# A change to a kernel

A Trainium2 kernel in raw Bass. Each change is traced through the code before it is run; then its result is given, and at the end why.

## The inputs

From the reference program:

~~~python
kernel_name = 'mk_seq_preln_d1_jaxref_r4_9e9750'
~~~

The reference program's inputs, by name, type and shape:

~~~text
L0_attn_X: float32 [2, 2048, 256]
L0_attn_Wq: float32 [256, 256]
L0_attn_Wv: float32 [256, 256]
L0_attn_q_norm_w: float32 [16, 16]
L0_attn_v_norm_w: float32 [16, 16]
L0_ffn_Wg: float32 [256, 32]
L0_ffn_W1: float32 [32, 256, 128]
L0_ffn_W2: float32 [32, 128, 256]
L0_ffn_W3: float32 [32, 256, 128]
L0_ffn_Ws1: float32 [256, 256]
L0_ffn_Ws2: float32 [256, 256]
L0_ffn_Ws3: float32 [256, 256]
~~~

## The kernel

This version passes the check below. Parts that the changes do not touch are left out, as marked.

~~~python
from contextlib import ExitStack
import concourse.bass as bass
from concourse import mybir
F32 = mybir.dt.float32
BF16 = mybir.dt.bfloat16
I32 = mybir.dt.int32
U32 = mybir.dt.uint32
ALU = mybir.AluOpType
ACT = mybir.ActivationFunctionType
AX_X = mybir.AxisListType.X
P = 128
LN_EPS = 1e-5
RMS_EPS = 1e-8
TOP_K = 4
# ... lines 15 to 20 left out
def pipelined(eng, n, unroll, lead, depth, step, before_loop=None):
    def peeled(i):
        def tile_of(skew):
            return Tile(i - skew, (i - skew) % 4, i // unroll) if 0 <= i - skew < n else None
        step(tile_of)
    def looped(r, k):
        def tile_of(skew):
            return Tile(r * unroll + (k - skew), (k - skew) % unroll if unroll == 4 else (k - skew) % 2, r)
        step(tile_of)
    assert lead % unroll == 0 and n % unroll == 0
    for i in range(lead):
        peeled(i)
    if before_loop is not None:
        before_loop()
    with eng.Fori(lead // unroll, n // unroll) as r:
        for k in range(unroll):
            looped(r, k)
    for i in range(n, n + depth):
        peeled(i)
def wait(eng, sem, count, most=None):
    if isinstance(count, int):
        if count <= 0:
            return
        if most is not None:
            count = min(count, most)
    eng.wait_ge(sem, count)
def wait_at_ends(eng, sem, count, most=None):
    if isinstance(count, int):
        wait(eng, sem, count, most)
def build(nc, X, Wq, Wv, q_norm_w, v_norm_w, Wg, W1, W2, W3, Ws1, Ws2, Ws3, out):
    B, L, D = X.shape
    H, d = q_norm_w.shape
    E = Wg.shape[1]
    F = W1.shape[2]
    FS = Ws1.shape[1]
    T = B * L
    NT = T // P
    NTB = L // P
    KC = D // P
# ... lines 60 to 64 left out
    NJ = PAIRS // P + E
# ... lines 66 to 71 left out
    with ctx:
# ... lines 73 to 90 left out
        ident = sb("ident", [P, P])
        tri = sb("tri", [P, P])
        keep = sb("keep", [P, NT + 2])
        wqc = sb("wqc", [P, KC])
        wvc = sb("wvc", [P, KC])
        wg = sb("wg", [P, KC, E])
# ... lines 97 to 99 left out
        head_mask = sb("head_mask", [P, KC, P])
        tri_bf = sb("tri_bf", [P, P], BF16)
        ones_bf = sb("ones_bf", [P, P], BF16)
        eidx_i = sb("eidx_i", [P, NJ // 4], I32)
        eidx = sb("eidx", [P, NJ // 4])
        ebase = sb("ebase", [P, E])
        pair_i = sb("pair_i", [P, NT * TOP_K], I32)
        pair_all = sb("pair_all", [P, NT, TOP_K])
        st = sb("st", [P, 6])
        mv1 = sb("mv1", [P, 2, 2])
        rs1 = sb("rs1", [P, 2])
        st2 = sb("st2", [P, 6])
        mv2 = sb("mv2", [P, 2, 2])
        rs2 = sb("rs2", [P, 2])
        ss = sb("ss", [P, 2, 2 * H])
# ... lines 115 to 125 left out
        w_raw = sb("w_raw", [P, KC * P])
        w_bd = sb("w_bd", [P, 2, KC * P])
        lg = sb("lg", [P, 2, E])
        m8 = sb("m8", [P, 8])
        nmx = sb("nmx", [P, 2])
        ex = sb("ex", [P, 2, E])
        se = sb("se", [P, 2])
        rin = sb("rin", [P, 1])
        prob = sb("prob", [P, E])
        t8 = sb("t8", [P, 8])
        ix = sb("ix", [P, 8], U32)
        ixf = sb("ixf", [P, TOP_K])
        oh = sb("oh", [P, TOP_K, E])
        ohr = sb("ohr", [P, TOP_K, E])
        mask = sb("mask", [P, 2, E], BF16)
        mcum = sb("mcum", [P, 2, E], BF16)
        rk = sb("rk", [P, E])
        place = sb("place", [P, E])
        pos = sb("pos", [P, TOP_K])
        posi = sb("posi", [P, 2, TOP_K], I32)
        pid = sb("pid", [P, 2, TOP_K])
        posi_all = sb("posi_all", [P, NT, TOP_K], I32)
        wts = sb("wts", [P, NT, TOP_K])
# ... lines 149 to 155 left out
        sq = part(512)
        qm = part(512).rearrange("p (r g l) -> p r g l", r=2, g=2)
        qn = part(512).rearrange("p (b c) -> p b c", b=2)
        qT = part(256).rearrange("p (g l) -> p g l", g=2)
        vp = part(2 * NP_ * 3 * d).rearrange("p (b n k e) -> p b n k e", b=2, n=NP_, k=3)
        xn = part(512).rearrange("p (b c) -> p b c", b=2)
        xnT = part(512).rearrange("p (b g m) -> p b g m", b=2, g=2)
        oT = part(512).rearrange("p (b g l) -> p b g l", b=2, g=2)
        xn2 = part(512).rearrange("p (b c) -> p b c", b=2)
        x2T = part(512).rearrange("p (b g l) -> p b g l", b=2, g=2)
        wqv = part(KC * 512).rearrange("p (k c) -> p k c", k=KC)
# ... lines 167 to 209 left out
        pT0, pT1, pQV, pO = pb("pT0"), pb("pT1"), pb("pQV"), pb("pO")
        pS = [pb(f"pS{j}") for j in range(4)]
# ... lines 212 to 220 left out
        S = {n: sem(n) for n in names}
        stored = [sem(f"stored{b}") for b in range(2)]
        scattered = [sem(f"scattered{b}") for b in range(2)]
# ... lines 224 to 228 left out
        lead_a = 8
        POOL_CONSTS = 27
        def settled(eng, sem, count):
            wait(eng, sem, count)
            if not isinstance(count, int):
                eng.sem_inc(passed[eng.engine], 1)
        block = ctx.enter_context(nc.Block())
        @block.sync
        def _(sp):
            sp.dma_start(xall[:, 0:lead_a, :], x_tiles[:, 0:lead_a, :]).then_inc(S["x_first"], 16)
# ... lines 239 to 244 left out
            sp.dma_start(wg[:], Wg.rearrange("(k p) e -> p k e", p=P)).then_inc(S["wg_in"], 16)
            sp.dma_start(xall[:, lead_a:NT, :], x_tiles[:, lead_a:NT, :]).then_inc(S["x_rest"], 16)
# ... lines 247 to 255 left out
            def step(tile_of):
                if (a := tile_of(3)) is not None:
                    wait(sp, S["xn2_done"], a.t + 1)
                    sp.dma_start(xn2_rows.rearrange("(t p) c -> t p c", p=P)[bass.ds(a.t, 1)].rearrange("a p c -> (a p) c"),
                                 xn2[:, a.b, :]).then_inc(stored[a.b], 16)
            pipelined(sp, NT, 2, lead_a, 5, step)
            sp.wait_ge(S["o_ps"], NT)
            sp.wait_ge(S["ot_ps"], NT)
            sp.wait_ge(S["logits_ps"], NT)
            for b in range(2):
                sp.wait_ge(stored[b], 16 * NT // 2)
# ... lines 267 to 273 left out
            def out_step(tile_of):
                if (a := tile_of(0)) is not None:
                    wait(sp, S["summed"], a.t + 1)
                    sp.dma_start(out_tiles[bass.ds(a.t, 1)].rearrange("a p c -> (a p) c"),
                                 xall[:, bass.ds(a.t, 1), :].rearrange("p a c -> p (a c)")).then_inc(final[a.b], 16)
            pipelined(sp, NT, 2, 2, 0, out_step)
            for b in range(2):
                sp.wait_ge(final[b], 16 * NT // 2)
        @block.gpsimd
        def _(pool):
            def pool_wait(sem, count, most=None):
                settled(pool, sem, count)
            pool.memset(pad, float(PAIRS)).then_inc(S["consts_pool"], 1)
# ... lines 287 to 316 left out
            chain(pool.memset(w_bd[:], 0.0))
            chain(pool.memset(vp, 0.0))
            chain(pool.memset(mcum[:], 0.0))
# ... lines 320 to 323 left out
            pool.wait_ge(S["lists_padded"], 16)
            def scatter(a, k):
                pool.indirect_dma_start(out=lists, out_offset=bass.IndirectOffsetOnAxis(ap=posi[:, a.b, k:k + 1], axis=0),
                                        in_=pid[:, a.b, k:k + 1], in_offset=None).then_inc(scattered[a.b], 16)
            def step(tile_of):
                if (a := tile_of(0)) is not None:
                    pool_wait(S["mean1"], a.t + 1)
                    pool_wait(S["xn_done"], a.t - 1)
                    pool.tensor_scalar(var1[:], mv1[:, a.b, 1:2], LN_EPS, None, ALU.add).then_inc(S["var1_done"], 1)
# ... lines 333 to 339 stand in the diff
                    pool_wait(S["pid_done"], a.t + 1)
# ... lines 341 to 357 stand in the diff
                    pool.tensor_tensor(gg[:], guess[:], guess[:], ALU.mult).then_inc(S["gg_done"], 1)
                    pool_wait(S["msq_done"], a.t + 1)
                    pool_wait(S["gg_done"], a.t + 1)
                    pool.tensor_tensor(mgg[:], msq[:], gg[:], ALU.mult).then_inc(S["mgg_done"], 1)
                    pool_wait(S["mgg_done"], a.t + 1)
# ... lines 363 to 375 stand in the diff
            for n, rows_n in enumerate((P, NJ - P)):
                pool.indirect_dma_start(out=lj[0:rows_n, n, :], out_offset=None, in_=lists_blocks,
                                        in_offset=bass.IndirectOffsetOnAxis(ap=blk_i[0:rows_n, n:n + 1], axis=0)
                                        ).then_inc(S["tab_lj_in"], 16)
            pool.wait_ge(S["tab_done"], 1)
            def expert_step(tile_of):
                if (a := tile_of(1)) is not None:
                    pool_wait(S["xT_ps"], a.t - 3)
                    pool_wait(S["bcopy"], a.t + 1)
                    pool.indirect_dma_start(out=xg[:, a.ring, :], out_offset=None, in_=xn2_rows,
                                            in_offset=bass.IndirectOffsetOnAxis(ap=tok_b[:, a.ring:a.ring + 1], axis=0)
                                            ).then_inc(gathered[a.ring], 16)
            pipelined(pool, NJ, 4, 8, 8, expert_step)
# ... lines 389 to 391 left out
            def rows_step(tile_of):
                if (a := tile_of(0)) is not None:
                    pool_wait(S["summed"], a.t - 3)
                    pool_wait(S["rcopy"], a.t + 1)
                    for k in range(TOP_K):
                        pool.indirect_dma_start(out=rows[:, a.ring, k, :], out_offset=None, in_=y_rows,
                                                in_offset=bass.IndirectOffsetOnAxis(ap=row_b[:, a.ring, k:k + 1], axis=0)
                                                ).then_inc(rows_in[a.ring], 16)
            pipelined(pool, NT, 4, 4, 0, rows_step)
        @block.scalar
        def _(act):
            for k in range(KC):
# ... lines 404 to 426 stand in the diff
                        for g in range(KC):
# ... lines 428 to 470 stand in the diff
                    wait(act, S["xT_ps"], a.t + 1)
                    wait(act, S["hb_ps"], a.t - 1)
                    act.copy(xgT[:, a.b], pT0[:, 0:D].rearrange("p (g m) -> p g m", g=KC)).then_inc(S["xT_done"], 1)
                if (a := tile_of(5)) is not None:
                    wait(act, S["hb_ps"], a.t + 1)
                    wait(act, S["ge_done"], a.t - 1)
                    act.activation(sge[:, a.b, :], pS[a.b][:, 0:F], ACT.Silu).then_inc(S["sge_done"], 1)
                if (a := tile_of(6)) is not None:
                    wait(act, S["y_ps"], a.t + 1)
                    wait(act, put[a.ring], (a.t - a.ring) * 4)
                    act.copy(y[:, a.ring, :], pS[2 + a.b][:, 0:D]).then_inc(S["y_done"], 1)
            pipelined(act, NJ, 4, 8, 8, expert_step)
            for b in range(4):
                act.wait_ge(put[b], 16 * NJ // 4)
            def shared_step(tile_of):
                if (a := tile_of(0)) is not None:
                    for m in range(FC):
                        wait(act, S["h_ps"], FC * a.t + m + 1)
                        wait(act, S["gsh_done"], FC * (a.t - 1) + m + 1)
                        act.activation(sg[:, m, :], pS[2 * m][:], ACT.Silu).then_inc(S["silu_done"], 1)
            pipelined(act, NG, 2, 2, 1, shared_step)
        @block.tensor
        def _(pe):
            pe.wait_ge(S["w_in"], 32)
            pe.wait_ge(S["consts_pool"], POOL_CONSTS)
            for k in range(KC):
                for n, w in enumerate((wq_in, wv_in)):
                    for o in range(KC):
                        at = n * D + o * P
                        last = pe.transpose((pT0, pT1)[k][:, at:at + P], w[:, o, k * P:(k + 1) * P], ident[:])
                last.then_inc(S["wt_ps"], 1)
            pe.wait_ge(S["wt_done"], KC)
# ... lines 503 to 513 stand in the diff
                        pe.matmul(pO[:, g * P:(g + 1) * P], w_bd[:, a.b, g * P:(g + 1) * P], qT[:, g, :],
                                  start=(g == 0), stop=False, skip_group_check=True)
                    for g in range(KC):
                        for r in range(2):
                            for j in range(4):
                                last = pe.matmul(pO[32 * j:32 * j + 32, g * P:(g + 1) * P],
# ... lines 520 to 596 stand in the diff
            pe.wait_ge(S["tab_blk"], 1)
            for n in range(2):
                last = pe.matmul(pT1[0:1, n * P:(n + 1) * P], ejc[:, n:n + 1], ident[:], start=True, stop=True)
            last.then_inc(S["erow_ps"], 1)
            pe.wait_ge(S["tab_lj_in"], 32)
            pe.transpose(pT0[:, 0:P], lj[:, 0, :], ident[:])
            pe.transpose(pT0[:, P:NJ], lj[0:NJ - P, 1, :], ident[0:NJ - P, 0:NJ - P]).then_inc(S["tab_ps"], 1)
            pe.wait_ge(S["tab_done"], 1)
# ... lines 605 to 607 left out
            pe.wait_ge(S["masked"], 2 * NT)
            number = [pe.alloc_register(f"expert{n}") for n in range(4)]
            def load_number(a):
                pe.reg_load(number[a.ring], erow[0:1, bass.ds(a.t, 1)])
            def expert_of(a):
                return nc.s_assert_within(pe.snap(number[a.ring]), 0, E - 1, skip_runtime_bounds_check_because="the table holds experts 0 .. E-1 only")
            def expert_step(tile_of):
                if (a := tile_of(4)) is not None:
                    wait(pe, gathered[a.ring], (a.t - a.ring) * 4 + 16)
                    wait(pe, S["xT_done"], a.t)
                    for g in range(KC):
                        last = pe.transpose(pT0[:, g * P:(g + 1) * P], xg[:, a.ring, g * P:(g + 1) * P], ident[:])
                    last.then_inc(S["xT_ps"], 1)
                if (a := tile_of(6)) is not None:
                    wait(pe, S["ge_done"], a.t + 1)
                    wait(pe, S["gT_done"], a.t)
                    pe.transpose(pT1[:, 0:P], ge[:, a.b, :], ident[:]).then_inc(S["gT_ps"], 1)
                if (a := tile_of(5)) is not None:
# ... lines 626 to 628 left out
                    for k in range(KC):
                        last = pe.matmul(pS[a.b][:, 0:2 * F], xgT[:, a.b, k, :],
                                         w13[:, bass.ds(e, 1), k, :, :].rearrange("p a n f -> p (a n f)"),
                                         start=(k == 0), stop=(k == KC - 1))
                    last.then_inc(S["hb_ps"], 1)
# ... lines 634 to 645 left out
            def shared_step(tile_of):
                if (a := tile_of(0)) is not None:
                    for m in range(FC):
                        wait(pe, S["gsh_done"], FC * (a.t - 1) + m + 1)
                        for n in range(2):
                            for k in range(KC):
                                last = pe.matmul(pS[2 * m + n][:], ws13[:, k, n, m * P:(m + 1) * P],
                                                 x2T_all[:, k, bass.ds(a.t * TG, TG)], start=(k == 0), stop=(k == KC - 1))
                        last.then_inc(S["h_ps"], 1)
                if (a := tile_of(1)) is not None:
                    wait(pe, S["gsh_done"], FC * (a.t + 1))
                    for q in range(TG // P):
                        wait(pe, S["z_done"], 4 * a.t + q - 1)
                        for m in range(FC):
                            last = pe.matmul((pQV, pO)[q % 2][:, 0:D], gsh[:, a.b, m, q * P:(q + 1) * P], ws2[:, m, :],
                                             start=(m == 0), stop=(m == FC - 1))
                        last.then_inc(S["z_ps"], 1)
            pipelined(pe, NG, 2, 4, 1, shared_step)
        @block.vector
        def _(dve):
# ... lines 666 to 674 left out
            chain(dve.tensor_scalar(par_f[:, 0:1], par_f[:, 1:2], -1.0, 1.0, ALU.mult, ALU.add))
            chain(dve.tensor_copy(eidx[:], eidx_i[:]))
            chain(dve.tensor_copy(pair_all[:].rearrange("p t k -> p (t k)"), pair_i[:]))
            chain(dve.tensor_scalar(ebase[:], eidx[:, 0:E], float(T), None, ALU.mult))
            for r in range(2):
                chain(dve.tensor_scalar(mwq[:, r, :], wqc[:], par_f[:, r:r + 1], None, ALU.mult))
            for g in range(KC):
                chain(dve.tensor_scalar(head_mask[:, g, :], head_mask[:, g, :], wqc[:, g:g + 1], None, ALU.mult))
            chain(dve.tensor_copy(jc[:], jc_i[:]))
# ... lines 684 to 690 stand in the diff
                    dve.tensor_tensor(qn[:, a1.b, :].rearrange("p (h e) -> p h e", e=d), pQV[:, 0:D].rearrange("p (h e) -> p h e", e=d),
                                      rr[:, a1.b, 0:H].unsqueeze(2).to_broadcast([P, H, d]), ALU.mult).then_inc(S["qn_done"], 1)
                    wait(dve, S["o_ps"], a1.t - 1)
# ... lines 694 to 800 stand in the diff
                ins.then_inc(S["tabs"], 1)
                dve.wait_ge(S["tabs"], r[0])
            dve.wait_ge(S["cnt_ps"], 1)
            tab(dve.tensor_scalar(cnt_i[:], pT1[:, 0:E], float(P - 1), None, ALU.add))
            tab(dve.tensor_scalar(nt_i[:], cnt_i[:], 7, None, ALU.logical_shift_right))
            tab(dve.tensor_copy(ntf[:], nt_i[:]))
            tab(dve.tensor_tensor_scan(endt[:], ones_f[:], ntf[:], 0.0, ALU.mult, ALU.add))
            for n in range(2):
                tab(dve.tensor_scalar(behind[:, n, :], endt[:], jc[:, n:n + 1], None, ALU.is_le))
            tab(dve.tensor_reduce(ej[:], behind[:], AX_X, ALU.add))
            tab(dve.tensor_tensor(bnt[:], behind[:], ntf[:].unsqueeze(1).to_broadcast([P, 2, E]), ALU.mult))
            tab(dve.tensor_reduce(stj[:], bnt[:], AX_X, ALU.add))
            tab(dve.tensor_tensor(jrel[:], jc[:], stj[:], ALU.subtract))
            tab(dve.scalar_tensor_tensor(out=blk[:], in0=ej[:], scalar=float(NBE), in1=jrel[:], op0=ALU.mult, op1=ALU.add))
            tab(dve.tensor_scalar(blk_i[:], blk[:], float(NB), None, ALU.min))
            tab(dve.tensor_scalar(ejc[:], ej[:], float(E - 1), None, ALU.min))
# ... lines 817 to 830 left out
            dve.tensor_copy(erow[:], pT1[0:1, 0:256]).then_inc(S["erow_done"], 1)
# ... lines 832 to 836 left out
            def expert_step(tile_of):
                if (a := tile_of(0)) is not None and a.ring == 0:
                    wait(dve, S["row_tab"], a.turn)
                    dve.tensor_scalar(moved[:], place_ef[:], eidx[:, bass.ds(a.turn, 1)], shift[:, bass.ds(a.turn, 1)],
                                      ALU.is_equal, ALU.mult).then_inc(S["moved_done"], 1)
                if (a := tile_of(0)) is not None and a.ring == 2:
                    wait(dve, S["moved_done"], a.turn + 1)
                    dve.tensor_tensor(rowf[:], rowf[:], moved[:], ALU.add).then_inc(S["row_tab"], 1)
                if (a := tile_of(0)) is not None:
                    wait(dve, gathered[a.ring], (a.t - a.ring) * 4)
                    dve.tensor_copy(tok_b[:, a.ring:a.ring + 1], tok_i[:, bass.ds(a.t, 1)]).then_inc(S["bcopy"], 1)
                if (a := tile_of(6)) is not None:
                    wait(dve, S["gT_ps"], a.t + 1)
                    wait(dve, S["y_ps"], a.t - 1)
                    dve.tensor_copy(geT[:, a.b, :], pT1[:, 0:P]).then_inc(S["gT_done"], 1)
                if (a := tile_of(5)) is not None:
                    wait(dve, S["sge_done"], a.t + 1)
                    wait(dve, S["gT_ps"], a.t - 1)
                    dve.tensor_tensor(ge[:, a.b, :], sge[:, a.b, :], pS[a.b][:, F:2 * F], ALU.mult).then_inc(S["ge_done"], 1)
# ... lines 856 to 860 left out
            def group_step(tile_of):
                if (a := tile_of(0)) is not None:
                    for m in range(FC):
                        wait(dve, S["silu_done"], FC * a.t + m + 1)
                        wait(dve, S["z_ps"], QT_ * (a.t - 1))
                        dve.tensor_tensor(gsh[:, a.b, m, :], sg[:, m, :], pS[2 * m + 1][:], ALU.mult).then_inc(S["gsh_done"], 1)
                if (a := tile_of(1)) is not None:
                    for q in range(QT_):
# ... lines 869 to 871 left out
                        dve.tensor_tensor(xt, xt, (pQV, pO)[q % 2][:, 0:D], ALU.add).then_inc(S["z_done"], 1)
                        wait(dve, S["z_done"], t + 1)
                        wait(dve, rows_in[q], 16 * TOP_K * (a.t + 1))
                        for k in range(TOP_K):
# ... lines 876 to 878 left out
                            if k < TOP_K - 1:
                                ins.then_inc(S["added"], 1)
                                wait(dve, S["added"], (TOP_K - 1) * t + k + 1)
# ... lines 882 to 905 left out
~~~

## The check

Each version is built for the chip and then run in the instruction-level simulator with its race detector on. The run must end, and the outputs must be finite and agree with the reference within bounds. A version can fail by a data race, a semaphore race, a deadlock, NaN or inf, wrong values, a read of memory that it has not written, or a refusal by the build. The simulator fills memory that was never written with NaN and refuses most reads of bytes that still belong to an earlier tile.

## Change 1, to the kernel above

~~~diff
--- before.py
+++ after.py
@@ -333,7 +333,7 @@
                     pool_wait(S["var1_done"], a.t + 1)
                     pool.tensor_tensor(rs1[:, a.b:a.b + 1], var1[:], minus_half[:], ALU.pow
                                        ).then_inc(S["rstd1"], 1)
-                if (a := tile_of(5)) is not None:
+                if (a := tile_of(6)) is not None:
                     pool_wait(scattered[a.b], (a.t - a.b) * 32, None)
                     pool.tensor_copy(pid[:, a.b, :], pair_all[:, bass.ds(a.t, 1), :].rearrange("p a k -> p (a k)")
                                      ).then_inc(S["pid_done"], 1)
@@ -341,17 +341,14 @@
                     pool_wait(S["pos_done"], a.t + 1)
                     scatter(a, 0)
                     scatter(a, 1)
-                if (a := tile_of(3)) is not None:
+                if (a := tile_of(4)) is not None:
                     pool_wait(S["mean2"], a.t + 1)
                     pool_wait(S["xn2_done"], a.t - 1)
                     pool.tensor_scalar(var2[:], mv2[:, a.b, 1:2], LN_EPS, None, ALU.add).then_inc(S["var2_done"], 1)
                     pool_wait(S["var2_done"], a.t + 1)
                     pool.tensor_tensor(rs2[:, a.b:a.b + 1], var2[:], minus_half[:], ALU.pow
                                        ).then_inc(S["rstd2"], 1)
-                if (a := tile_of(5)) is not None:
-                    scatter(a, 2)
-                    scatter(a, 3)
-                if (a := tile_of(0)) is not None:
+                if (a := tile_of(1)) is not None:
                     pool_wait(S["guess_done"], a.t + 1)
                     pool_wait(S["v_done"], a.t - 1)
                     pool.tensor_scalar(msq[:], ss[:, a.b, :], RMS_EPS, None, ALU.add).then_inc(S["msq_done"], 1)
@@ -363,13 +360,16 @@
                     pool.tensor_scalar(fac[:], mgg[:], -0.5, 1.5, ALU.mult, ALU.add).then_inc(S["fac_done"], 1)
                     pool_wait(S["fac_done"], a.t + 1)
                     pool.tensor_tensor(rr[:, a.b, :], guess[:], fac[:], ALU.mult).then_inc(S["rms_done"], 1)
-                if (a := tile_of(1)) is not None:
+                if (a := tile_of(6)) is not None:
+                    scatter(a, 2)
+                    scatter(a, 3)
+                if (a := tile_of(2)) is not None:
                     for j in range(2):
                         pool_wait(S["s_copied"], 2 * a.t + j + 1)
                         v = s_sb[:, j].rearrange("p g r l -> p (g r) l")
                         pool.affine_select(out=v, in_=v, compare_op=ALU.is_ge, fill=0.0, base=0,
                                            pattern=[[0, 4], [1, P]], channel_multiplier=-1).then_inc(S["masked_pool"], 1)
-            pipelined(pool, NT, 2, lead_a, 5, step)
+            pipelined(pool, NT, 2, lead_a, 6, step)
             pool.wait_ge(S["tab_blk"], 1)
             for b in range(2):
                 pool.wait_ge(scattered[b], 64 * NT // 2)
@@ -404,23 +404,16 @@
                 act.wait_ge(S["wt_ps"], k + 1)
                 act.copy(wqv[:, k, :], (pT0, pT1)[k][:]).then_inc(S["wt_done"], 1)
             def step(tile_of):
-                if (a := tile_of(4)) is not None:
+                if (a := tile_of(5)) is not None:
                     wait(act, S["nmx_done"], a.t + 1)
                     wait(act, S["prob_done"], a.t - 1)
                     act.activation(ex[:, a.b, :], lg[:, a.b, :], ACT.Exp, bias=nmx[:, a.b:a.b + 1], scale=1.0,
                                    accum_out=se[:, a.b:a.b + 1]).then_inc(S["exp_done"], 1)
+                if (a := tile_of(1)) is not None:
+                    wait(act, S["qv_ps"], a.t + 1)
+                    wait(act, S["ss_done"], a.t)
+                    act.activation(sq, pQV[:], ACT.Square, scale=float(d) ** -0.5).then_inc(S["sq_done"], 1)
                 if (a := tile_of(2)) is not None:
-                    wait(act, S["o_ps"], a.t + 1)
-                    wait(act, S["ot_ps"], a.t - 1)
-                    for g in range(KC):
-                        last = act.activation(oT[:, a.b, g, :], pO[:, g * P:(g + 1) * P], ACT.Copy, scale=wvc[:, g:g + 1])
-                    last.then_inc(S["oT_done"], 1)
-                if (a := tile_of(0)) is not None:
-                    wait(act, S["xnT_ps"], a.t + 1)
-                    wait(act, S["qv_ps"], a.t - 1)
-                    wait(act, S["scores_ps"], 4 * (a.t - 1))
-                    act.copy(xnT[:, a.b], pT0[:, 0:D].rearrange("p (g m) -> p g m", g=KC)).then_inc(S["xnT_done"], 1)
-                if (a := tile_of(1)) is not None:
                     wait(act, S["qT_ps"], a.t + 1)
                     wait(act, S["scores_ps"], 4 * a.t)
                     for r in range(2):
@@ -428,43 +421,52 @@
                             last = act.activation(qm[:, r, g, :], pT1[:, g * P:(g + 1) * P], ACT.Copy,
                                                   scale=mwq[:, r, g:g + 1])
                     last.then_inc(S["qm_done"], 1)
-                    wait(act, S["o_ps"], a.t)
-                    act.copy(qT, pT1[:, 0:D].rearrange("p (g m) -> p g m", g=KC)).then_inc(S["qT_done"], 1)
-                if (a := tile_of(0)) is not None:
-                    wait(act, S["qv_ps"], a.t + 1)
-                    wait(act, S["ss_done"], a.t)
-                    act.activation(sq, pQV[:], ACT.Square, scale=float(d) ** -0.5).then_inc(S["sq_done"], 1)
+                if (a := tile_of(1)) is not None:
                     wait(act, S["ss_done"], a.t + 1)
                     act.activation(lnm[:], ss[:, a.b, :], ACT.Ln, bias=eps_col[:]).then_inc(S["ln_done"], 1)
                     wait(act, S["ln_done"], a.t + 1)
                     wait(act, S["rms_done"], a.t)
                     act.activation(guess[:], lnm[:], ACT.Exp, scale=-0.5).then_inc(S["guess_done"], 1)
                 if (a := tile_of(3)) is not None:
+                    wait(act, S["o_ps"], a.t + 1)
+                    wait(act, S["ot_ps"], a.t - 1)
+                    for g in range(KC):
+                        last = act.activation(oT[:, a.b, g, :], pO[:, g * P:(g + 1) * P], ACT.Copy, scale=wvc[:, g:g + 1])
+                    last.then_inc(S["oT_done"], 1)
+                if (a := tile_of(2)) is not None:
+                    wait(act, S["o_ps"], a.t)
+                    act.copy(qT, pT1[:, 0:D].rearrange("p (g m) -> p g m", g=KC)).then_inc(S["qT_done"], 1)
+                if (a := tile_of(4)) is not None:
                     wait(act, S["x2T_ps"], a.t + 1)
                     wait(act, S["logits_ps"], a.t - 1)
                     src = pT0[:, 0:D].rearrange("p (g m) -> p g m", g=KC)
                     act.copy(x2T[:, a.b], src)
                     act.copy(x2T_all[:].rearrange("p k (t l) -> p k t l", l=P)[:, :, bass.ds(a.t, 1), :].rearrange("p k a l -> p k (a l)"),
                              src).then_inc(S["x2T_done"], 1)
-                if (a := tile_of(1)) is not None:
+                if (a := tile_of(2)) is not None:
                     for j in range(2):
                         wait(act, S["scores_ps"], 4 * a.t + j + 1)
                         wait(act, S["o_ps"], a.t)
                         act.copy(s_sb[:, j].rearrange("p g r l -> p (g r l)"), pS[j][:]).then_inc(S["s_copied"], 1)
-                if (a := tile_of(4)) is not None:
+                if (a := tile_of(0)) is not None:
+                    wait(act, S["xnT_ps"], a.t + 1)
+                    wait(act, S["qv_ps"], a.t - 1)
+                    wait(act, S["scores_ps"], 4 * (a.t - 1))
+                    act.copy(xnT[:, a.b], pT0[:, 0:D].rearrange("p (g m) -> p g m", g=KC)).then_inc(S["xnT_done"], 1)
+                if (a := tile_of(5)) is not None:
                     wait(act, S["rank_ps"], a.t + 1)
                     wait(act, S["placed_done"], a.t)
                     act.copy(rk[:], pT1[:, 0:E]).then_inc(S["rk_done"], 1)
-                if (a := tile_of(3)) is not None:
+                if (a := tile_of(4)) is not None:
                     wait(act, S["logits_ps"], a.t + 1)
                     wait(act, S["nmx_done"], a.t - 1)
                     wait(act, S["exp_done"], a.t - 1)
-                    act.copy(lg[:, a.b, :], pO[:, D:D + E]).then_inc(S["lg_done"], 1)
+                    act.copy(lg[:, a.b, :], pO[:, 0:E]).then_inc(S["lg_done"], 1)
             act.wait_ge(S["wc_in"], 64)
             act.wait_ge(S["consts_pool"], POOL_CONSTS)
             act.wait_ge(S["consts_dve"], 8)
             act.preload_act_table_set("natural_log_exp_and_others")
-            pipelined(act, NT, 2, lead_a, 5, step)
+            pipelined(act, NT, 2, lead_a, 6, step)
             act.preload_act_table(ACT.Silu)
             def expert_step(tile_of):
                 if (a := tile_of(4)) is not None:
@@ -503,11 +505,31 @@
             pe.wait_ge(S["consts_dve"], 5)
             pe.wait_ge(S["wg_in"], 16)
             def step(tile_of):
+                if (a := tile_of(1)) is not None:
+                    wait(pe, S["xnT_done"], a.t + 1)
+                    wait(pe, S["v_done"], a.t)
+                    for k in range(KC):
+                        last = pe.matmul(pQV[:], xnT[:, a.b, k, :], wqv[:, k, :], start=(k == 0), stop=(k == KC - 1))
+                    last.then_inc(S["qv_ps"], 1)
+                if (a := tile_of(4)) is not None:
+                    wait(pe, S["oT_done"], a.t + 1)
+                    wait(pe, S["masked"], 2 * a.t + 4, 2 * NT)
+                    wait_at_ends(pe, S["x2_done"], a.t)
+                    for g in range(KC):
+                        last = pe.transpose(pS[3][:, g * P:(g + 1) * P], oT[:, a.b, g, :], ident[:])
+                    last.then_inc(S["ot_ps"], 1)
                 if (a := tile_of(2)) is not None:
+                    wait(pe, S["qn_done"], a.t + 1)
+                    wait(pe, S["rk_done"], a.t - 3)
+                    wait(pe, S["qT_done"], a.t)
+                    for g in range(KC):
+                        last = pe.transpose(pT1[:, g * P:(g + 1) * P], qn[:, a.b, g * P:(g + 1) * P], ident[:])
+                    last.then_inc(S["qT_ps"], 1)
+                if (a := tile_of(3)) is not None:
                     wait(pe, S["qT_done"], a.t + 1)
                     wait(pe, S["state_done"], a.t)
-                    wait(pe, S["oT_done"], a.t)
                     wait(pe, S["lg_done"], a.t - 1)
+                    wait_at_ends(pe, S["oT_done"], a.t)
                     wait(pe, S["masked"], 2 * a.t + 2)
                     wait(pe, S["masked_pool"], 2 * a.t + 2)
                     for g in range(KC):
@@ -520,77 +542,55 @@
                                                  vp[:, a.b, 4 * g + j, r:r + 2, :], s_sb[:, j, g, r, :],
                                                  start=False, stop=(r == 1), skip_group_check=True)
                     last.then_inc(S["o_ps"], 1)
-                if (a := tile_of(3)) is not None:
-                    wait(pe, S["oT_done"], a.t + 1)
-                    wait(pe, S["rk_done"], a.t - 1)
-                    wait_at_ends(pe, S["qT_done"], a.t + 2, NT)
-                    wait_at_ends(pe, S["x2_done"], a.t)
-                    for g in range(KC):
-                        last = pe.transpose(pT1[:, g * P:(g + 1) * P], oT[:, a.b, g, :], ident[:])
-                    last.then_inc(S["ot_ps"], 1)
-                if (a := tile_of(0)) is not None:
-                    wait(pe, S["xn_done"], a.t + 1)
-                    wait(pe, S["x2T_done"], a.t - 3)
-                    wait_at_ends(pe, S["xnT_done"], a.t)
-                    wait_at_ends(pe, S["raw_done"], a.t - 1)
-                    for g in range(KC):
-                        last = pe.transpose(pT0[:, g * P:(g + 1) * P], xn[:, a.b, g * P:(g + 1) * P], ident[:])
-                    last.then_inc(S["xnT_ps"], 1)
-                if (a := tile_of(1)) is not None:
-                    wait(pe, S["qn_done"], a.t + 1)
-                    wait(pe, S["x2_done"], a.t - 1)
-                    wait_at_ends(pe, S["qT_done"], a.t)
-                    for g in range(KC):
-                        last = pe.transpose(pT1[:, g * P:(g + 1) * P], qn[:, a.b, g * P:(g + 1) * P], ident[:])
-                    last.then_inc(S["qT_ps"], 1)
+                if (a := tile_of(2)) is not None:
                     wait(pe, S["v_done"], a.t + 1)
-                    wait(pe, S["xnT_done"], a.t + 2, NT)
+                    wait_at_ends(pe, S["raw_done"], a.t)
                     wait_at_ends(pe, S["x2T_done"], a.t - 2)
                     for g in range(KC):
                         last = pe.matmul(pT0[:, g * P:(g + 1) * P], xn[:, a.b, g * P:(g + 1) * P],
                                          vp[:, a.b, 4 * g:4 * g + 4, 0:3:2, :], start=True, stop=True)
                     last.then_inc(S["state_ps"], 1)
-                if (a := tile_of(0)) is not None:
-                    wait(pe, S["xnT_done"], a.t + 1)
-                    wait(pe, S["v_done"], a.t)
-                    for k in range(KC):
-                        last = pe.matmul(pQV[:], xnT[:, a.b, k, :], wqv[:, k, :], start=(k == 0), stop=(k == KC - 1))
-                    last.then_inc(S["qv_ps"], 1)
-                if (a := tile_of(1)) is not None:
                     wait(pe, S["qm_done"], a.t + 1)
-                    wait(pe, S["masked"], 2 * a.t)
-                    wait(pe, S["s_copied"], 2 * a.t)
+                    wait(pe, S["x2_done"], a.t - 1)
+                    wait_at_ends(pe, S["masked"], 2 * a.t)
+                    wait_at_ends(pe, S["s_copied"], 2 * a.t)
                 for g in range(KC):
-                    if (a := tile_of(1)) is not None:
+                    if (a := tile_of(2)) is not None:
                         for j in range(4):
                             last = pe.matmul(pS[j][:, g * 256:(g + 1) * 256], xnT[32 * j:32 * j + 32, a.b, g, :],
                                              qm[32 * j:32 * j + 32, :, g, :], start=(g == 0), stop=True,
                                              skip_group_check=True)
                             if g == KC - 1:
                                 last.then_inc(S["scores_ps"], 1)
-                    if g == 0 and (a := tile_of(3)) is not None:
+                    if g == 0 and (a := tile_of(4)) is not None:
                         wait(pe, S["xn2_done"], a.t + 1)
                         wait(pe, S["raw_done"], a.t + 3, NT)
                         wait_at_ends(pe, S["x2T_done"], a.t)
                         for c in range(KC):
                             last = pe.transpose(pT0[:, c * P:(c + 1) * P], xn2[:, a.b, c * P:(c + 1) * P], ident[:])
                         last.then_inc(S["x2T_ps"], 1)
-                if (a := tile_of(4)) is not None:
+                if (a := tile_of(0)) is not None:
+                    wait(pe, S["xn_done"], a.t + 1)
+                    wait(pe, S["x2T_done"], a.t - 3)
+                    wait_at_ends(pe, S["raw_done"], a.t - 1)
+                    for g in range(KC):
+                        last = pe.transpose(pT0[:, g * P:(g + 1) * P], xn[:, a.b, g * P:(g + 1) * P], ident[:])
+                    last.then_inc(S["xnT_ps"], 1)
+                if (a := tile_of(5)) is not None:
                     wait(pe, S["mask_done"], a.t + 1)
                     wait(pe, S["mcum_done"], a.t)
                     wait(pe, S["qT_done"], a.t + 4, NT)
-                    wait_at_ends(pe, S["x2_done"], a.t + 2, NT)
                     wait_at_ends(pe, S["rk_done"], a.t)
                     pe.matmul(pT1[:, 0:E], tri_bf[:], mask[:, a.b, :], start=True, stop=False)
                     pe.matmul(pT1[:, 0:E], ones_bf[:], mcum[:, a.b, :], start=False, stop=True).then_inc(S["rank_ps"], 1)
-                if (a := tile_of(3)) is not None:
+                if (a := tile_of(4)) is not None:
                     wait(pe, S["x2T_done"], a.t + 1)
                     wait(pe, S["oT_done"], a.t + 2, NT)
                     wait_at_ends(pe, S["lg_done"], a.t)
                     for k in range(KC):
-                        last = pe.matmul(pO[:, D:D + E], x2T[:, a.b, k, :], wg[:, k, :], start=(k == 0), stop=(k == KC - 1))
+                        last = pe.matmul(pO[:, 0:E], x2T[:, a.b, k, :], wg[:, k, :], start=(k == 0), stop=(k == KC - 1))
                     last.then_inc(S["logits_ps"], 1)
-            pipelined(pe, NT, 2, lead_a, 5, step)
+            pipelined(pe, NT, 2, lead_a, 6, step)
             pe.wait_ge(S["mcum_done"], NT)
             pe.wait_ge(S["rk_done"], NT)
             pe.matmul(pT1[:, 0:E], ones_bf[:], mcum[:, NT % 2, :], start=True, stop=True).then_inc(S["cnt_ps"], 1)
@@ -684,7 +684,100 @@
             def x_tile(a):
                 return xall[:, bass.ds(a.t, 1), :].rearrange("p a c -> p (a c)")
             def step(tile_of):
-                a0, a1, a3, a4, a5 = (tile_of(s) for s in (0, 1, 3, 4, 5))
+                a0, a1, a2, a4, a5, a6 = (tile_of(s) for s in (0, 1, 2, 4, 5, 6))
+                if a0 is not None:
+                    dve.bn_stats(st[:], x_tile(a0)).then_inc(S["stats1"], 1)
+                if a6 is not None:
+                    wait(dve, S["rk_done"], a6.t + 1)
+                    dve.tensor_tensor(place[:], rk[:], ebase[:], ALU.add).then_inc(S["placed_done"], 1)
+                if a5 is not None:
+                    settled(dve, S["lg_done"], a5.t + 1)
+                    dve.max(m8[:], lg[:, a5.b, :]).then_inc(S["max_done"], 1)
+                if a0 is not None:
+                    settled(dve, S["stats1"], a0.t + 1)
+                    dve.bn_aggr(mv1[:, a0.b, :], st[:]).then_inc(S["mean1"], 1)
+                if a6 is not None:
+                    wait(dve, S["placed_done"], a6.t + 1)
+                    dve.tensor_tensor(ohr[:], oh[:], place[:].unsqueeze(1).to_broadcast([P, TOP_K, E]), ALU.mult
+                                      ).then_inc(S["place_done"], 1)
+                if a5 is not None:
+                    wait(dve, S["max_done"], a5.t + 1)
+                    wait(dve, S["exp_done"], a5.t - 1)
+                    dve.tensor_scalar(nmx[:, a5.b:a5.b + 1], m8[:, 0:1], -1.0, None, ALU.mult).then_inc(S["nmx_done"], 1)
+                if a6 is not None:
+                    wait(dve, S["place_done"], a6.t + 1)
+                    dve.tensor_reduce(pos[:], ohr[:], AX_X, ALU.add).then_inc(S["pos_kept"], 1)
+                if a6 is not None:
+                    wait(dve, S["pos_kept"], a6.t + 1)
+                    wait(dve, scattered[a6.b], (a6.t - a6.b) * 32)
+                    dve.tensor_copy(posi[:, a6.b, :], pos[:]).then_inc(S["pos_done"], 1)
+                    dve.tensor_copy(posi_all[:, bass.ds(a6.t, 1), :].rearrange("p a k -> p (a k)"), pos[:])
+                if a5 is not None:
+                    t1 = a5.t + 1
+                    wait(dve, S["exp_done"], t1)
+                    dve.reciprocal(rin[:], se[:, a5.b:a5.b + 1]).then_inc(S["rin_done"], 1)
+                if a4 is not None:
+                    wait(dve, S["ot_ps"], a4.t + 1)
+                    dve.tensor_tensor(x_tile(a4), x_tile(a4), pS[3][:, 0:D], ALU.add).then_inc(S["x2_done"], 1)
+                if a1 is not None:
+                    wait(dve, S["sq_done"], a1.t + 1)
+                    wait(dve, S["rms_done"], a1.t - 1)
+                    dve.tensor_reduce(ss[:, a1.b, :], sq.rearrange("p (h e) -> p h e", e=d), AX_X, ALU.add
+                                      ).then_inc(S["ss_done"], 1)
+                if a5 is not None:
+                    wait(dve, S["rin_done"], t1)
+                    dve.tensor_scalar(prob[:], ex[:, a5.b, :], rin[:], None, ALU.mult).then_inc(S["prob_done"], 1)
+                if a4 is not None:
+                    settled(dve, S["x2_done"], a4.t + 1)
+                    dve.bn_stats(st2[:], x_tile(a4)).then_inc(S["stats2"], 1)
+                if a5 is not None:
+                    settled(dve, S["prob_done"], t1)
+                    dve.max(t8[:], prob[:]).then_inc(S["top_done"], 1)
+                if a4 is not None:
+                    settled(dve, S["stats2"], a4.t + 1)
+                    dve.bn_aggr(mv2[:, a4.b, :], st2[:]).then_inc(S["mean2"], 1)
+                if a5 is not None:
+                    settled(dve, S["top_done"], t1)
+                    dve.max_index(ix[:], t8[:], prob[:]).then_inc(S["ix_done"], 1)
+                    dve.tensor_copy(wts[:, bass.ds(a5.t, 1), :].rearrange("p a k -> p (a k)"), t8[:, 0:TOP_K])
+                if a5 is not None:
+                    wait(dve, S["ix_done"], t1)
+                    dve.tensor_copy(ixf[:], ix[:, 0:TOP_K]).then_inc(S["ixf_done"], 1)
+                if a2 is not None:
+                    wait(dve, S["state_ps"], a2.t + 1)
+                    dve.scalar_tensor_tensor(out=w_raw[:], in0=w_raw[:], scalar=keep[:, bass.ds(a2.t, 1)], in1=pT0[:, 0:D],
+                                             op0=ALU.mult, op1=ALU.add).then_inc(S["raw_done"], 1)
+                if a5 is not None:
+                    wait(dve, S["ixf_done"], t1)
+                    dve.tensor_tensor(oh[:], eidx[:, 0:E].unsqueeze(1).to_broadcast([P, TOP_K, E]),
+                                      ixf[:].unsqueeze(2).to_broadcast([P, TOP_K, E]), ALU.is_equal).then_inc(S["oh_done"], 1)
+                if a2 is not None:
+                    wait(dve, S["raw_done"], a2.t + 1)
+                    wait(dve, S["o_ps"], a2.t)
+                    dve.scalar_tensor_tensor(out=w_bd[:, 1 - a2.b, :], in0=w_raw[:], scalar=keep[:, bass.ds(a2.t + 1, 1)],
+                                             in1=head_mask[:].rearrange("p g c -> p (g c)"), op0=ALU.mult, op1=ALU.mult
+                                             ).then_inc(S["state_done"], 1)
+                if a5 is not None:
+                    wait(dve, S["oh_done"], t1)
+                    with nc.allow_low_precision("0 and 1 are exact"):
+                        dve.tensor_reduce(mask[:, a5.b, :], oh[:].rearrange("p k e -> p e k"), AX_X, ALU.add
+                                          ).then_inc(S["mask_done"], 1)
+                if a0 is not None:
+                    wait(dve, S["rstd1"], a0.t + 1)
+                    wait(dve, S["state_ps"], a0.t - 1)
+                    dve.tensor_scalar(xn[:, a0.b, :], x_tile(a0), mv1[:, a0.b, 0:1], rs1[:, a0.b:a0.b + 1],
+                                      ALU.subtract, ALU.mult).then_inc(S["xn_done"], 1)
+                if a4 is not None:
+                    wait(dve, S["rstd2"], a4.t + 1)
+                    wait(dve, S["x2T_ps"], a4.t - 1)
+                    wait(dve, stored[a4.b], (a4.t - a4.b) * 8)
+                    dve.tensor_scalar(xn2[:, a4.b, :], x_tile(a4), mv2[:, a4.b, 0:1], rs2[:, a4.b:a4.b + 1],
+                                      ALU.subtract, ALU.mult).then_inc(S["xn2_done"], 1)
+                if a5 is not None:
+                    wait(dve, S["mask_done"], t1)
+                    wait(dve, S["rank_ps"], a5.t)
+                    dve.tensor_tensor(mcum[:, 1 - a5.b, :], mcum[:, a5.b, :], mask[:, a5.b, :], ALU.add
+                                      ).then_inc(S["mcum_done"], 1)
                 if a1 is not None:
                     wait(dve, S["rms_done"], a1.t + 1)
                     wait(dve, S["qT_ps"], a1.t - 1)
@@ -694,107 +787,14 @@
                     dve.tensor_tensor(vp[:, a1.b, :, 0:3:2, :], pQV[:, D:2 * D].rearrange("p (n r e) -> p n r e", r=2, e=d),
                                       rr[:, a1.b, H:2 * H].rearrange("p (n r) -> p n r", r=2).unsqueeze(3).to_broadcast([P, NP_, 2, d]),
                                       ALU.mult).then_inc(S["v_done"], 1)
-                if a0 is not None:
-                    dve.bn_stats(st[:], x_tile(a0)).then_inc(S["stats1"], 1)
-                if a5 is not None:
-                    wait(dve, S["rk_done"], a5.t + 1)
-                    dve.tensor_tensor(place[:], rk[:], ebase[:], ALU.add).then_inc(S["placed_done"], 1)
-                if a4 is not None:
-                    settled(dve, S["lg_done"], a4.t + 1)
-                    dve.max(m8[:], lg[:, a4.b, :]).then_inc(S["max_done"], 1)
-                if a0 is not None:
-                    settled(dve, S["stats1"], a0.t + 1)
-                    dve.bn_aggr(mv1[:, a0.b, :], st[:]).then_inc(S["mean1"], 1)
-                if a5 is not None:
-                    wait(dve, S["placed_done"], a5.t + 1)
-                    dve.tensor_tensor(ohr[:], oh[:], place[:].unsqueeze(1).to_broadcast([P, TOP_K, E]), ALU.mult
-                                      ).then_inc(S["place_done"], 1)
-                if a4 is not None:
-                    wait(dve, S["max_done"], a4.t + 1)
-                    wait(dve, S["exp_done"], a4.t - 1)
-                    dve.tensor_scalar(nmx[:, a4.b:a4.b + 1], m8[:, 0:1], -1.0, None, ALU.mult).then_inc(S["nmx_done"], 1)
-                if a5 is not None:
-                    wait(dve, S["place_done"], a5.t + 1)
-                    dve.tensor_reduce(pos[:], ohr[:], AX_X, ALU.add).then_inc(S["pos_kept"], 1)
-                if a0 is not None:
-                    wait(dve, S["rstd1"], a0.t + 1)
-                    wait(dve, S["state_ps"], a0.t - 1)
-                    dve.tensor_scalar(xn[:, a0.b, :], x_tile(a0), mv1[:, a0.b, 0:1], rs1[:, a0.b:a0.b + 1],
-                                      ALU.subtract, ALU.mult).then_inc(S["xn_done"], 1)
-                if a5 is not None:
-                    wait(dve, S["pos_kept"], a5.t + 1)
-                    wait(dve, scattered[a5.b], (a5.t - a5.b) * 32)
-                    dve.tensor_copy(posi[:, a5.b, :], pos[:]).then_inc(S["pos_done"], 1)
-                    dve.tensor_copy(posi_all[:, bass.ds(a5.t, 1), :].rearrange("p a k -> p (a k)"), pos[:])
-                if a4 is not None:
-                    t1 = a4.t + 1
-                    wait(dve, S["exp_done"], t1)
-                    dve.reciprocal(rin[:], se[:, a4.b:a4.b + 1]).then_inc(S["rin_done"], 1)
-                if a3 is not None:
-                    wait(dve, S["ot_ps"], a3.t + 1)
-                    dve.tensor_tensor(x_tile(a3), x_tile(a3), pT1[:, 0:D], ALU.add).then_inc(S["x2_done"], 1)
-                if a4 is not None:
-                    wait(dve, S["rin_done"], t1)
-                    dve.tensor_scalar(prob[:], ex[:, a4.b, :], rin[:], None, ALU.mult).then_inc(S["prob_done"], 1)
-                if a3 is not None:
-                    settled(dve, S["x2_done"], a3.t + 1)
-                    dve.bn_stats(st2[:], x_tile(a3)).then_inc(S["stats2"], 1)
-                if a4 is not None:
-                    settled(dve, S["prob_done"], t1)
-                    dve.max(t8[:], prob[:]).then_inc(S["top_done"], 1)
-                if a3 is not None:
-                    settled(dve, S["stats2"], a3.t + 1)
-                    dve.bn_aggr(mv2[:, a3.b, :], st2[:]).then_inc(S["mean2"], 1)
-                if a4 is not None:
-                    settled(dve, S["top_done"], t1)
-                    dve.max_index(ix[:], t8[:], prob[:]).then_inc(S["ix_done"], 1)
-                    dve.tensor_copy(wts[:, bass.ds(a4.t, 1), :].rearrange("p a k -> p (a k)"), t8[:, 0:TOP_K])
-                if a1 is not None:
-                    wait(dve, S["state_ps"], a1.t + 1)
-                    dve.scalar_tensor_tensor(out=w_raw[:], in0=w_raw[:], scalar=keep[:, bass.ds(a1.t, 1)], in1=pT0[:, 0:D],
-                                             op0=ALU.mult, op1=ALU.add).then_inc(S["raw_done"], 1)
-                if a4 is not None:
-                    wait(dve, S["ix_done"], t1)
-                    dve.tensor_copy(ixf[:], ix[:, 0:TOP_K]).then_inc(S["ixf_done"], 1)
-                if a1 is not None:
-                    wait(dve, S["raw_done"], a1.t + 1)
-                    wait(dve, S["o_ps"], a1.t)
-                    dve.scalar_tensor_tensor(out=w_bd[:, 1 - a1.b, :], in0=w_raw[:], scalar=keep[:, bass.ds(a1.t + 1, 1)],
-                                             in1=head_mask[:].rearrange("p g c -> p (g c)"), op0=ALU.mult, op1=ALU.mult
-                                             ).then_inc(S["state_done"], 1)
-                if a4 is not None:
-                    wait(dve, S["ixf_done"], t1)
-                    dve.tensor_tensor(oh[:], eidx[:, 0:E].unsqueeze(1).to_broadcast([P, TOP_K, E]),
-                                      ixf[:].unsqueeze(2).to_broadcast([P, TOP_K, E]), ALU.is_equal).then_inc(S["oh_done"], 1)
-                if a3 is not None:
-                    wait(dve, S["rstd2"], a3.t + 1)
-                    wait(dve, S["x2T_ps"], a3.t - 1)
-                    wait(dve, stored[a3.b], (a3.t - a3.b) * 8)
-                    dve.tensor_scalar(xn2[:, a3.b, :], x_tile(a3), mv2[:, a3.b, 0:1], rs2[:, a3.b:a3.b + 1],
-                                      ALU.subtract, ALU.mult).then_inc(S["xn2_done"], 1)
-                if a4 is not None:
-                    wait(dve, S["oh_done"], t1)
-                    with nc.allow_low_precision("0 and 1 are exact"):
-                        dve.tensor_reduce(mask[:, a4.b, :], oh[:].rearrange("p k e -> p e k"), AX_X, ALU.add
-                                          ).then_inc(S["mask_done"], 1)
-                if a0 is not None:
-                    wait(dve, S["sq_done"], a0.t + 1)
-                    wait(dve, S["rms_done"], a0.t - 1)
-                    dve.tensor_reduce(ss[:, a0.b, :], sq.rearrange("p (h e) -> p h e", e=d), AX_X, ALU.add
-                                      ).then_inc(S["ss_done"], 1)
-                if a4 is not None:
-                    wait(dve, S["mask_done"], t1)
-                    wait(dve, S["rank_ps"], a4.t)
-                    dve.tensor_tensor(mcum[:, 1 - a4.b, :], mcum[:, a4.b, :], mask[:, a4.b, :], ALU.add
-                                      ).then_inc(S["mcum_done"], 1)
-                if a1 is not None:
+                if a2 is not None:
                     for j in (2, 3):
-                        wait(dve, S["scores_ps"], 4 * a1.t + j + 1)
-                        wait(dve, S["o_ps"], a1.t)
+                        wait(dve, S["scores_ps"], 4 * a2.t + j + 1)
+                        wait(dve, S["o_ps"], a2.t)
                         dve.tensor_tensor(s_sb[:, j].rearrange("p g r l -> p (g r) l"), pS[j][:].rearrange("p (n l) -> p n l", l=P),
                                           tri[:].unsqueeze(1).to_broadcast([P, 4, P]), ALU.mult).then_inc(S["masked"], 1)
             dve.wait_ge(S["x_first"], 16)
-            pipelined(dve, NT, 2, lead_a, 5, step, lambda: dve.wait_ge(S["x_rest"], 16))
+            pipelined(dve, NT, 2, lead_a, 6, step, lambda: dve.wait_ge(S["x_rest"], 16))
             r = [0]
             def tab(ins, done="tabs"):
                 r[0] += 1
~~~

### Trace

1. The diff in order.
- Pool: skews move 5→6 (pid, pos, scatter), 3→4 (var2, rs2), 0→1 (rms), 1→2 (affine_select on `s_sb`). Scatters 2,3 come after rms. Depth is 6.
- ACT: exp and rk go to 5, sq and guess to 1, qm, qT and s_copied to 2, oT to 3, x2T and lg to 4; xnT stays at 0. `lg` now reads `pO[:, 0:E]`.
- PE: qv goes to 1, qT and state and scores to 2, o to 3, ot, x2T and logits to 4, rank to 5. ot moves from `pT1` to `pS[3]`, logits from `pO[:, D:D+E]` to `pO[:, 0:E]`.
- DVE: ss, qn and v at 1, state and masks at 2, x2 and xn2 at 4, softmax and top-k at 5, place and pos at 6. x2 reads `pS[3]`.

2. Loop coverage. `range(n, n + depth)` with depth 6 ends at i = NT+5, so skew 6 reaches tile NT-1. The lead is 8, so the loop starts with tile 2 at skew 6; no loop index is negative. Parity `(k - skew) % 2` agrees with r*2. SP keeps skew 3 and depth 5: its loop is separate, it covers tile NT-1 and waits `xn2_done` at t+1. `keep` at a2.t+1 reaches NT, inside NT+2. These close.

3. `pS[3]`, PE at iteration i. ot(i-4) overwrites the scores of i-3, read by DVE. `wait(pe, S["masked"], 2 * a.t + 4, 2 * NT)` is 2(i-2), so the masks of tiles 0..i-3 are done. At i=10: tile 6, count 16, tiles 0..7. Do scores(i-2) overwrite ot(i-4) before x2 reads it? `wait(pe, S["x2_done"], a.t - 1)` is i-3, which covers tile i-4. Is ot(i-5) read before ot(i-4)? In the loop the previous scores waited x2_done ≥ i-4; at the ends the explicit wait has the same value. The drain tile NT-1 waits masked 2NT, attainable. `start=(g == 0)` clears the bits ot left, and g=1 overwrites columns with clear bits.

4. `pO`. o(i-3) overwrites logits(i-5) and needs that read finished: `lg_done` at a.t-1 = i-4 covers tile i-5. It also needs oT(i-4) read: ot earlier in the same iteration waited `oT_done` i-3, with an explicit end wait too. Logits(i-4) now overlap o(i-3): `wait(pe, S["oT_done"], a.t + 2, NT)` is i-2, covering tile i-3. Logits' start clears the bank only after o is complete and read. The next o starts with g==0, so columns 0:E do not add onto logits and 128:256 are overwritten. Writer and reader name the same columns.

5. `pT1`. qT(i-2) follows rank(i-6): `rk_done` a.t-3 = i-5 covers it. Rank(i-5) follows qT(i-2): `qT_done` a.t+4 = i-1 covers tile i-2, and qm precedes that copy on ACT's FIFO. At i=5, tile 0, the count 4 covers tiles 0..3. At i=NT+4 it is capped at NT and `rk_done` ≥ NT-1 orders the previous rank. The removed x2_done waits guarded a use that has left this bank.

6. `pT0` order: state(i-2), x2T(i-4), xnT(i). State follows xnT(i-1): qv(i-1) waited `xnT_done` i. x2T waits `raw_done` a.t+3 = i-1, covering i-2. xnT waits `x2T_done` i-3, covering i-4. Where x2T is absent at the start, `raw_done` a.t-1 covers state. At i=NT+1 qv and xnT are absent; state NT-1 waits x2T_done ≥ NT-3, covering x2T(NT-4). Iteration NT's qv covered the last xnT copy. Closed.

7. Two-slot SBUF buffers under the longer skews.
- `xn[b]` for tile i overwrites i-2, read by state(i-2) in this iteration: `state_ps` a0.t-1 = i-1 covers it.
- `xnT[b]` overwrites i-2: `scores_ps` 4(i-1) and `qv_ps` i-1 cover both readers.
- `vp[b]` for i-1 overwrites i-3: `wait(dve, S["o_ps"], a1.t - 1)` is i-2, and state(i-3) is earlier on PE. `qn[b]` has `qT_ps` i-2.
- `w_bd[1-b]` from state(i-2) lands where o(i-3) reads: `o_ps` a2.t = i-2 covers it. o(t) needs state_done t, made by tile t-1.
- `oT` has ot_ps i-4, `x2T` logits_ps i-5, `xn2` x2T_ps i-5 plus `stored` (t-b)*8, which is 16 for t=2.

8. Single buffers. `qT` and `s_sb` for i-2 are written after o_ps ≥ i-2, so o(i-3) has read them. PE waits both `masked` and `masked_pool` before o. `qm` waits scores 4(i-2), covering tile i-3. `sq` waits ss_done i-1. `oh` for i-5 is written after ohr(i-6) in DVE order, with `place_done` waited between. `rk` waits placed_done i-5, covering tile i-6. `mcum[1-b]` waits rank_ps i-5. `posi` and `pid` wait 32(t-b), exactly four increments of 16 per earlier same-parity tile.

9. Is there a cycle inside an iteration? PE qv needs xnT(i-1) and v(i-2), both older. ot needs oT(i-4) and masks i-3, older. qT needs qn(i-2), older. o needs qT(i-3), pool masks i-3 and lg(i-5), older. State needs v(i-2). Thus ot, state and o proceed with no result of iteration i. Scores need qm, which ACT issues after exp(i-5) and sq(i-1). Exp needs nmx(i-5) near DVE's head; sq needs qv, already issued.

10. DVE: pos(i-6), then x2 from ot, then ss from sq, then top-k, then raw from state. xn(i) needs rstd1(i), first on Pool. xn2 needs rstd2(i-4): Pool's pid and first scatters precede it and need only pos(i-6), already issued, and older scatters. PE's x2T between the two score halves needs xn2(i-4) and raw(i-2), both ahead of DVE's mask wait. qn(i-1) needs Pool rms, needing ACT guess; guess follows qm (qT_ps available) and needs ss(i-1), earlier on DVE. Nothing returns to qn.

11. ACT's tail: oT(i-3) and qT have o. x2T(i-4) follows PE's transposes. s_copied follows the second score half, whose remaining inputs are older. xnT(i) needs xn(i) and x2T(i-4), the latter already issued by ACT. rk needs rank(i-5), whose mask and mcum precede DVE's qn. lg needs logits with x2T(i-4) and oT(i-3), both earlier on ACT. Pool's final `s_copied` wait resolves. No cycle in the loop.

12. Ends. At i=5 the rank of tile 0 asks qT_done 4, and ACT's qT(3) is issued in iteration 5: available. At i=4, x2T tile 0 asks raw_done 3, tile 2 of this iteration: available. In the drain, caps NT and 2NT match attainable counts. Later use of `pS[3]` follows logits(NT-1), whose x2T depends on xn2 and so on x2. Lines 605-607 are left out; the printed chain already orders that read.

13. Legality: a PE transpose to a PSUM bank and a DVE add with one PSUM input are lawful by the Trainium skill's PSUM page. No dtype or size grows.

14. No fault was found. The riskiest access is ot in `pS[3]`, shared with the scores; `masked` 2t+4 and `x2_done` a.t-1 close it in both directions. The overlapping logits region is closed by `oT_done` t+2 and `lg_done` t-1. The forecast is a pass, with remaining risk in the long cross-engine order and the omitted lines.

Verdict before the run: it passes the check (chance of passing: 86 in 100).

### Result

The version passed the check.

## Why change 1 passed

A near version failed with a data race:

~~~text
PsumBankConflict: PSUM bank conflict (core 0): DVE READ(pO) and the earlier PE WRITE(pO) both use PSUM bank 3, partitions 0-31, and nothing orders them: the earlier instruction is PE instruction #72 and engine DVE is only synchronized with PE instructions through #68.
Prior Instruction I-1785 :  PE Matmult out=[dt.float32@pO_set+128:[[512, 128], [1, 128]]] in=[dt.float32@w2_set+3712:[[8192, 128], [1, 128]], dt.float32@w_bd_set+384:[[512, 128], [1, 128]]] start_tensor_calc=False stop_tensor_calc=False tile_size=(128, 128) tile_position=(0, 0) 
[cut]
~~~

From that version to this one (the hunks that bear on the fault; 5 others are left out):

~~~diff
--- before.py
+++ after.py
@@ -514,10 +514,12 @@
                 if (a := tile_of(4)) is not None:
                     wait(pe, S["oT_done"], a.t + 1)
+                    wait(pe, S["masked"], 2 * a.t + 4, 2 * NT)
                     wait_at_ends(pe, S["x2_done"], a.t)
                     for g in range(KC):
-                        last = pe.transpose(pO[:, D + g * P:D + (g + 1) * P], oT[:, a.b, g, :], ident[:])
+                        last = pe.transpose(pS[3][:, g * P:(g + 1) * P], oT[:, a.b, g, :], ident[:])
                     last.then_inc(S["ot_ps"], 1)
                 if (a := tile_of(2)) is not None:
                     wait(pe, S["qn_done"], a.t + 1)
+                    wait(pe, S["rk_done"], a.t - 3)
                     wait(pe, S["qT_done"], a.t)
                     for g in range(KC):
@@ -548,4 +552,5 @@
                     last.then_inc(S["state_ps"], 1)
                     wait(pe, S["qm_done"], a.t + 1)
+                    wait(pe, S["x2_done"], a.t - 1)
                     wait_at_ends(pe, S["masked"], 2 * a.t)
                     wait_at_ends(pe, S["s_copied"], 2 * a.t)
@@ -710,5 +719,5 @@
                 if a4 is not None:
                     wait(dve, S["ot_ps"], a4.t + 1)
-                    dve.tensor_tensor(x_tile(a4), x_tile(a4), pO[:, D:2 * D], ALU.add).then_inc(S["x2_done"], 1)
+                    dve.tensor_tensor(x_tile(a4), x_tile(a4), pS[3][:, 0:D], ALU.add).then_inc(S["x2_done"], 1)
                 if a1 is not None:
                     wait(dve, S["sq_done"], a1.t + 1)
~~~

The place most exposed is the output of the `oT` transposes. PE issues ot(i-4), qT(i-2) and then o(i-3) in one iteration, while DVE adds ot(i-4) with only `wait(dve, S["ot_ps"], a4.t + 1)` before it.

In the near version, ot stood in `pO[:, D:2 * D]` beside o in the same bank, and nothing made o(i-3) wait for `x2_done`. The message names a DVE read of `pO` against a PE write at `pO_set+128` with operand `w_bd_set+384`. That is the g=1 `w_bd` matmul of an odd tile. Sync reached #68 and the write is #72. Two qT transposes and the g=0 matmul fit between them, so #68 is likely the last ot transpose.

Here ot lies in `pS[3]`, which o never writes. The next PE write there is scores(i-2), held by `wait(pe, S["x2_done"], a.t - 1)`. That is count i-3 and covers tile i-4. In the other direction, `masked` at 2(i-2) clears the scores of i-3 before ot arrives.

The logits, which stay in `pO` and move from `pO[:, D:D + E]` to `pO[:, 0:E]` over o's columns, are kept apart by `oT_done` at i-2 and `lg_done` at i-4. The deciding rule is that accesses by two engines to one bank and quadrant need an order, whatever their columns. The message and the Trainium skill's PSUM page both state it.

The trace in hindsight. The forecast was right. Step 3 decided it: `masked` 2(i-2), which is 16 at i=10, and `x2_done` i-3 recount correctly. Step 4 closed the other shared bank, with `oT_done` i-2 and `lg_done` i-4. Step 12 touched left-out lines but rested on the printed chain. The pass settles, for the simulated run, the doubt about the long cross-engine order in steps 9 to 11. A run on a chip: not run.

To carry over. When stages are reskewed and PSUM results change banks, check for each reader on another engine that the next PE write anywhere in that bank is ordered after that reader, by a wait on its semaphore or through other waits. Disjoint columns give no protection.
